# A change to a kernel

A Trainium2 kernel in raw Bass. Each change is traced through the code before it is run; then its result is given, and at the end why.

## The inputs

From the reference program:

~~~python
kernel_name = 'mk_adaln_d1_jaxref_r8_d61b3a'
_drawn_inputs = setup_inputs
def setup_inputs(seed: int=0):
    np.random.seed(seed)
    _w = jnp.asarray
    def _L0_attn_setup():
        import jax, jax.numpy as jnp
        import numpy as np
        INFTY_APPROX = 1e+30
        ROTARY_BASE = 10000.0
        ATTN_SCALE = 1.0 / 128.0
        def rope(x):
            T, D = (x.shape[-2], x.shape[-1])
            half = D // 2
            pos = jnp.arange(T, dtype=jnp.float32)[:, None]
            freqs = jnp.power(ROTARY_BASE, -jnp.arange(half, dtype=jnp.float32) / half)[None, :]
            rad = pos * freqs
            cos = jnp.cos(rad).astype(x.dtype)
            sin = jnp.sin(rad).astype(x.dtype)
            even, odd = jnp.split(x, 2, axis=-1)
            r_even = even * cos - odd * sin
            r_odd = even * sin + odd * cos
            return jnp.concatenate([r_even, r_odd], axis=-1)
        key = jax.random.key(seed)
        ks = jax.random.split(key, 5)
        B, T, M, H, D = (2, 256, 256, 16, 128)
        stddev = M ** (-0.5)
        return {'x': jax.random.normal(ks[0], (B, T, M), dtype=jnp.float32), 'wq': stddev * jax.random.normal(ks[1], (M, H, D), dtype=jnp.float32), 'wk': stddev * jax.random.normal(ks[2], (M, H, D), dtype=jnp.float32), 'wv': stddev * jax.random.normal(ks[3], (M, H, D), dtype=jnp.float32), 'wo': stddev * jax.random.normal(ks[4], (H, D, M), dtype=jnp.float32)}
    _L0_attn_in = _L0_attn_setup()
    def _L0_ffn_setup():
        import jax, jax.numpy as jnp
        import numpy as np
        B, S, H, E, K, I = (2, 128, 256, 32, 8, 96)
        key = jax.random.key(seed)
        ks = jax.random.split(key, 5)
        scaled = lambda k, shp, fan: jax.random.normal(k, shp, jnp.float32) * fan ** (-0.5)
        return {'hidden_states': jax.random.normal(ks[0], (B, S, H), jnp.float32), 'router_w': scaled(ks[1], (E, H), H), 'w_gate': scaled(ks[2], (E, H, I), H), 'w_up': scaled(ks[3], (E, H, I), H), 'w_down': scaled(ks[4], (E, I, H), I)}
    _L0_ffn_in = _L0_ffn_setup()
    _L0_c = _w((lambda *s: np.random.randn(*s).astype(np.float32) * 0.05)(4, 256))
    _L0_wmod = _w((lambda *s: np.random.randn(*s).astype(np.float32) * 0.05)(256, 6 * 256) * 256 ** (-0.5))
    _d = {'L0_attn_x': _L0_attn_in['x'], 'L0_attn_wq': _L0_attn_in['wq'], 'L0_attn_wk': _L0_attn_in['wk'], 'L0_attn_wv': _L0_attn_in['wv'], 'L0_attn_wo': _L0_attn_in['wo'], 'L0_ffn_router_w': _L0_ffn_in['router_w'], 'L0_ffn_w_gate': _L0_ffn_in['w_gate'], 'L0_ffn_w_up': _L0_ffn_in['w_up'], 'L0_ffn_w_down': _L0_ffn_in['w_down'], 'L0_c': _L0_c, 'L0_wmod': _L0_wmod}
    _x0 = _d['L0_attn_x']
    _d['L0_attn_x'] = jax.random.normal(jax.random.fold_in(jax.random.key(seed), 1), (4, 512, 256), dtype=_x0.dtype)
    del _x0
    return _d
def setup_inputs(seed=0):
    import zlib
    import numpy as np
    out = dict(_drawn_inputs(seed))
    spreads = {}
    factors = {'L0_attn_wq': 7.871, 'L0_attn_wk': 7.798}
    for name, (base, spread) in spreads.items():
        noise = np.random.default_rng([zlib.crc32(name.encode()), seed]).standard_normal(out[name].shape)
        drawn = base * np.exp(spread * noise) if base else spread * noise
        out[name] = jnp.asarray(drawn.astype(out[name].dtype))
    for name, factor in factors.items():
        out[name] = (out[name] * factor).astype(out[name].dtype)
    return out
~~~

## The kernel

This version passes the check below. Parts that the changes do not touch are left out, as marked.

~~~python
import numpy as np
import concourse.bass as bass
from concourse import mybir
from contextlib import ExitStack
F32 = mybir.dt.float32
F32R = mybir.dt.float32r
BF16 = mybir.dt.bfloat16
ALU = mybir.AluOpType
ACT = mybir.ActivationFunctionType
AX = mybir.AxisListType
P = 128
B, T, M = 4, 512, 256
H, D = 16, 128
E, I, TOPK = 32, 96, 8
N = B * T
NT = N // P
TB = T // P
C = M // P
HEADS = B * H
PAIRS = H // 2
PER_PAIR = 2 * B
LOOPS = PAIRS - 1
FIRST = 3
CH = E * I // P
STEPS = CH * B
GROUP = 3
PER_GROUP = GROUP * B
GROUPS = CH // GROUP
FIRST_STEP = PER_GROUP + 3
EPS = 1e-5
KS = 3 * E
QB = [3, 2, 1, 0]
SA, CA, GA, SB_, CB, GB = range(6)
Y_CREDIT = 4
ADD_CREDIT = 1
def build(nc, x, xT, cT, wmod, rwT, rope, ident, identb, maskb, selb, wqk, wv, wo, wgu, wd, outT):
    ctx = ExitStack()
    with ctx:
        def sb(name, shape, dt=F32):
            return ctx.enter_context(nc.sbuf_tensor(name, shape, dt))
        def sem(name):
            return ctx.enter_context(nc.semaphore(name))
        accT = sb("accT", [P, C, N])
# ... lines 44 to 61 left out
        h_f = sb("h_f", [P, 4, T])
# ... lines 63 to 66 left out
        def ab(name, shape, dt=F32):
            return att.enter_context(nc.sbuf_tensor(name, shape, dt))
# ... lines 69 to 108 left out
        sil = sb("sil", [P, 2, T])
        silw = sb("silw", [P, 2, T])
        hv = sb("hv", [P, 2, T])
        hv_hi = sb("hv_hi", [P, 2, T], F32R)
        hv_lo = sb("hv_lo", [P, 2, T], F32R)
        PS = ctx.enter_context(nc.psum_tensor("PS", [P, 8, T], F32))
# ... lines 115 to 127 left out
        ld_sel = sem("ld_sel")
# ... lines 129 to 142 left out
        h_ready = sem("h_ready")
        h_hi = sem("h_hi")
        h_lo = sem("h_lo")
# ... lines 146 to 171 left out
        x1_measured = sem("x1_measured")
        x1_copied = sem("x1_copied")
# ... lines 174 to 181 left out
        wlo_e = sem("wlo_e")
        g_done = sem("g_done")
        wb_done = sem("wb_done")
        u_done = sem("u_done")
        down_done = sem("down_done")
        sil_done = sem("sil_done")
        silw_done = sem("silw_done")
        hv_done = sem("hv_done")
        hv_hi_done = sem("hv_hi_done")
        hv_lo_done = sem("hv_lo_done")
        y_added = sem("y_added")
        block = ctx.enter_context(nc.Block())
        def reach(eng, s, v):
            if not isinstance(v, int) or v > 0:
                eng.wait_ge(s, v)
        def place(s):
            return (s % GROUP, s // GROUP) if s < PER_GROUP else ((s // B) % GROUP, s % B)
        def x1_bank(u):
            return (0, 1, 0, 1, 2, 3, 6, 7)[u]
        def h2_bank(i):
            return (0, 1, 4, 5, 5, 5, 5, 5)[i]
        def cols(b):
            return slice(b * T, (b + 1) * T)
# ... lines 205 to 247 left out
        def _(pe):
# ... lines 249 to 252 left out
            def modulation(q0, q1):
# ... lines 254 to 257 left out
                last.then_inc(mod_done, 1)
            def turn_h(i, bank):
                b, c = divmod(i % (B * C), C)
                pe.wait_ge(normed_x, NT * (i // (B * C)) + (b + 1) * TB)
                for t in range(TB):
                    last = nc.tensor.transpose(PS[:, bank, t * P:(t + 1) * P],
                                               xn[:, b * TB + t, c * P:(c + 1) * P], id_f[:, :])
                last.then_inc(ln_turned, 1)
            def turn_x1(u):
                for i in range(2 * u, 2 * u + 2):
                    for c in range(C):
                        o = (i % 2) * M + c * P
                        last = nc.tensor.transpose(PS[:, x1_bank(u), o:o + P], accT[:, c, i * P:(i + 1) * P], id_f[:, :])
                last.then_inc(x1_turned, 1)
# ... lines 272 to 303 left out
            def head(base, s, last_heads=False):
                m = base + s
                par = s % 2
                def score(o):
                    qb = QB[o]
                    w = max(qb + 1, 2) * P
                    if o == 0:
                        pe.wait_ge(rot_lo_done, m * 2 + 2)
                    reach(pe, exped, m * 4 + (o - 1) if not isinstance(m, int) or m * 4 + o - 1 > 0 else 0)
                    q = slice(qb * P, (qb + 1) * P)
                    mm3(Sp[:, o % 2, 0:w], rot_hi[:, par, 0, q], rot_lo[:, par, 0, q],
                        rot_hi[:, par, 1, 0:w], rot_lo[:, par, 1, 0:w], 0, 2)
                    nc.tensor.matmul(Sp[:, o % 2, q], id_b[:, :], mask_b[:, :],
                                     start=False, stop=True).then_inc(scored, 1)
# ... lines 318 to 328 left out
                def qk(k):
                    if not more:
                        return
                    if k == 0 and nxt < 2:
                        pe.wait_ge(wlo_qk, base // 4 + ((s + 1) // 4 + nj + 1) if isinstance(base, int)
                                   else pair * 2 + ((s + 1) // PER_PAIR * 2 + nj + 1))
                    if k == 0 and nj == 0 and isinstance(m, int) and m < PER_PAIR and nb > 0:
                        pe.wait_ge(h_lo, (nb + 1) * C)
                    pe.wait_ge(roped, m * 2 + (k + 1))
                    proj_qk(nj, nb, k)
                pair = base_pair[0]
                if s in (1, 2) and isinstance(m, int):
                    i = (s + 1) * C
                    pe.wait_ge(v_out, s + 2)
                    turn_h(i, 7)
                qk(0)
                score(0)
                if s in (1, 2) and isinstance(m, int):
                    pe.wait_ge(h_ready, i + 1)
                    turn_h(i + 1, 7)
                if last_heads and s == HEADS - 1:
                    pe.wait_ge(added, HEADS - 4 + ADD_CREDIT)
                    pe.wait_ge(roped, 2 * HEADS)
                    turn_x1(0)
                    turn_x1(1)
                score(1)
                qk(1)
                score(2)
                if last_heads and s == HEADS - 1:
                    for u in range(2, 4):
                        pe.wait_ge(x1_measured, u - 1)
                        pe.wait_ge(x1_copied, u - 1)
                        turn_x1(u)
                if not isinstance(m, int) or m >= 1:
                    pe.wait_ge(pt_out, m * 4)
# ... lines 364 to 369 left out
                if not last_heads or s < HEADS - 2:
                    v = (s + 2) % PER_PAIR
                    if v == 0:
                        pe.wait_ge(wlo_v, (s + 2) // PER_PAIR + 1 if isinstance(base, int) else pair + ((s + 2) // PER_PAIR + 1))
                    if not isinstance(m, int) or m >= 3:
                        pe.wait_ge(added, m + (ADD_CREDIT - 2))
                    if isinstance(m, int) and m <= 2:
                        pe.wait_ge(h_lo, 2 * C)
                        pe.wait_ge(h_ready, (m + 2) * C)
                    if isinstance(m, int) and m == 2:
                        pe.wait_ge(h_lo, 3 * C)
                    pe.wait_ge(v_out, m + 2)
                    proj_v(v // 2, v % 2)
# ... lines 383 to 387 left out
                turn(3)
            def y_stage(y, s, pair, last_heads=False):
                if s % PER_PAIR == 0:
                    pe.wait_ge(wlo_o, s // PER_PAIR + 1 if isinstance(y, int) else pair + (s // PER_PAIR + 1))
                pe.wait_ge(ao_lo_done, y + (2 - s % 2))
                pe.wait_ge(added, y + ADD_CREDIT)
                pe.wait_ge(v_out, min(y + 5, HEADS) if isinstance(y, int) else y + 5)
                proj_o((s // 2) % 2, s % 2)
            base_pair = [0]
            pe.sem_inc(projected, Y_CREDIT)
            pe.wait_ge(h_lo, C)
            pe.wait_ge(wlo_qk, 1)
            proj_qk(0, 0, 0)
            proj_qk(0, 0, 1)
            for i in range(C, 2 * C):
                pe.wait_ge(h_ready, i - 1)
                turn_h(i, 4 + i % 2)
            pe.wait_ge(wlo_v, 1)
# ... lines 406 to 409 left out
            proj_v(0, 1)
            pe.wait_ge(h_ready, 2 * C)
            pe.wait_ge(ld_mask, 32)
            for m in range(FIRST):
                head(0, m)
            pe.wait_ge(h_lo, B * C)
            with pe.Fori(0, LOOPS) as p:
                base_pair[0] = p
# ... lines 418 to 432 left out
            def logits(half):
                pe.wait_ge(h2_ready, 2 * C * (half + 1))
                pe.wait_ge(ld_router, 16)
                for i in range(NT // 2):
                    tok = slice((half * NT // 2 + i) * P, (half * NT // 2 + i + 1) * P)
                    for c in range(C):
                        last = nc.tensor.matmul(PS[:, 5, i * E:(i + 1) * E], h2_f[:, c, tok], rw_sb[:, c, :],
                                                start=(c == 0), stop=(c == C - 1))
                last.then_inc(logits_done, 1)
            def turn_w(half):
                pe.wait_ge(w_split, half + 1)
                wps = PS[:, 5, :].bitcast(BF16)
                for i in range(NT // 2):
                    last = nc.tensor.transpose(wps[0:KS, i * P:(i + 1) * P],
                                               w_b[:, half * NT // 2 + i].rearrange("p s e -> p (s e)"), id_b[:, :])
                last.then_inc(wT_done, 1)
# ... lines 449 to 453 left out
            logits(0)
            def gate_up(j, b, k, t):
                bank = (0 if k == 0 else 2) + t % 2
                for c in range(C):
                    last = mm3(PS[:, bank], gu_hi[:, j, c, k], gu_lo[:, j, c, k],
                               hT_hi[:, c, cols(b)], hT_lo[:, c, cols(b)], c, C)
                return last
# ... lines 461 to 465 left out
            def select(base, s, grp):
                t = base + s
                j, b = place(s)
                if isinstance(base, int):
                    chunk = j if s < PER_GROUP else s // B
                    sel = sel_b[:, chunk * P:(chunk + 1) * P]
                else:
                    sel = sel_b[:, bass.ds(grp * (GROUP * P) + (s // B) * P, P)]
                bank = 4 + s % 2 if s >= PER_GROUP else 4
                if s < PER_GROUP:
                    pe.wait_ge(wT_ready, b // 2 + 1)
                reach(pe, silw_done, t if s <= PER_GROUP else t - 1)
                nc.tensor.matmul(PS[:, bank], sel, wT_b[:, cols(b)], start=True, stop=True).then_inc(wb_done, 1)
            def step(base, s, grp):
                t = base + s
                j, b = place(s)
                if s >= PER_GROUP and b == 0:
                    pe.wait_ge(wlo_e, grp + (s // B + 1) if isinstance(base, int) else grp * GROUP + (s // B + 1))
                reach(pe, sil_done, t - 1)
                gate_up(j, b, 0, s).then_inc(g_done, 1)
                if s >= PER_GROUP:
                    select(base, s, grp)
                else:
                    after_gate(s)
                reach(pe, hv_done, t - 1)
                gate_up(j, b, 1, s).then_inc(u_done, 1)
                if s >= PER_GROUP:
                    down_stage(t - 1, s - 1)
            def down_stage(t, s):
                pe.wait_ge(hv_lo_done, t + 1)
                reach(pe, y_added, t)
                down(place(s)[0], s % 2)
            def turn_h2_late(i):
                reach(pe, h2_ready, i if i > 2 * C else 0)
                turn_h(B * C + i, h2_bank(i))
            def after_gate(t):
                if t == 2:
                    pe.wait_ge(wT_ready, 1)
                    turn_h2_late(4)
                if t == 3:
                    turn_h2_late(7)
                if t == 6:
                    turn_w(1)
            def after_up(t):
                if t == 2:
                    turn_h2_late(5)
            def after_down(t):
                if t == 2:
                    turn_h2_late(6)
                if t == 3:
                    logits(1)
            pe.wait_ge(h_lo, B * C + C)
            for t in range(2):
                pe.wait_ge(wlo_e, t + 1)
                pe.wait_ge(x1_copied, t + 5)
                step(0, t, 0)
            turn_w(0)
            pe.wait_ge(ld_sel, 16)
            select(0, 0, 0)
            select(0, 1, 0)
            pe.wait_ge(x1_copied, NT // 2)
            down_stage(0, 0)
            for t in range(2, PER_GROUP):
                if t == 2:
                    pe.wait_ge(wlo_e, GROUP)
                if t % GROUP == 0:
                    pe.wait_ge(h_lo, B * C + C * (t // GROUP + 1))
                step(0, t, 0)
                after_up(t)
                select(0, t, 0)
                down_stage(t - 1, t - 1)
                after_down(t)
            for t in range(PER_GROUP, FIRST_STEP):
                step(0, t, 0)
            with pe.Fori(0, GROUPS - 2) as g:
                for s in range(FIRST_STEP, FIRST_STEP + PER_GROUP):
                    step(g * PER_GROUP, s, g)
            for t in range(FIRST_STEP + (GROUPS - 2) * PER_GROUP, STEPS):
                step(0, t, 0)
            down_stage(STEPS - 1, STEPS - 1)
        @block.scalar
        def _(act):
# ... lines 548 to 561 left out
            def h_high(b):
                for c in range(C):
                    i = b * C + c
                    act.wait_ge(h_ready, i + 1)
                    nc.scalar.activation(hT_hi[:, c, cols(b)], h_f[:, i % 4], ACT.Copy).then_inc(h_hi, 1)
            def deviation(n, t0, t1):
                act.wait_ge(var_ready, n)
                nc.scalar.activation(std[:, t0:t1], std[:, t0:t1], ACT.Sqrt).then_inc(std_ready, 1)
# ... lines 570 to 576 left out
            def split_e(j, n, used):
                act.wait_ge(ld_e[j], n)
                reach(act, down_done, used)
                nc.scalar.activation(gu_hi[:, j], raw_gu[:, j], ACT.Copy)
                nc.scalar.activation(d_hi[:, j], raw_d[:, j], ACT.Copy).then_inc(whi_e, 1)
            def v_copy(v, s):
                act.wait_ge(v_done, v + 1)
                if not isinstance(v, int) or v >= 4:
                    act.wait_ge(pv_done, v - (2 + s % 2))
                nc.scalar.activation(vals[:, (s // 2) % 2, 2 * (s % 2):2 * (s % 2) + 2, :],
                                     VYp.rearrange("p (t d) -> p t d", t=2), ACT.Copy).then_inc(v_out, 1)
            def head(base, s, pair, last_heads=False):
                m = base + s
                par = s % 2
                def exp(o):
                    qb = QB[o]
                    w = (qb + 1) * P
                    act.wait_ge(maxed, m * 4 + (o + 1))
                    reach(act, turned, m * 4 + (o - 3) if not isinstance(m, int) or m > 0 else 0)
                    nc.scalar.activation(prob[:, qb, 0:w], Sp[:, o % 2, 0:w], ACT.Exp, bias=negmax[:, par, o:o + 1],
                                         accum_out=rowsum[:, par, o:o + 1]).then_inc(exped, 1)
# ... lines 598 to 626 left out
                if not isinstance(m, int) or m >= 1:
                    out_high(m - 1, s - 1)
                pt_copy(0)
                if last_heads and s == HEADS - 1:
                    copy_x1(2)
                    copy_x1(3)
                if not last_heads or s < HEADS - 2:
                    v_copy(m + 2, s + 2)
                exp(3)
                pt_copy(1)
                if more:
                    rot_high(m + 1, s + 1, 1)
                pt_copy(2)
                pt_copy(3)
                if last_heads and s == HEADS - 2:
                    act.wait_ge(qk_done, 2 * HEADS)
                    act.wait_ge(v_done, HEADS)
                    act.wait_ge(wlo_o, PAIRS)
                    split_e(0, 32, 0)
# ... lines 646 to 648 left out
            def copy_x1(u):
                act.wait_ge(x1_measured, u + 1)
                nc.scalar.activation(xn[:, 2 * u:2 * u + 2, :],
                                     PS[:, x1_bank(u)].rearrange("p (t m) -> p t m", t=2),
                                     ACT.Copy).then_inc(x1_copied, 1)
            def rot_high(h, s, k):
                act.wait_ge(rotated, h * 2 + (k + 1))
                reach(act, scored, h * 4 - 4 if not isinstance(h, int) or h > 1 else 0)
                nc.scalar.activation(rot_hi[:, s % 2, k], rot_f[:, k], ACT.Copy).then_inc(rot_hi_done, 1)
            def out_high(h, s):
                act.wait_ge(pv_done, h + 1)
                act.wait_ge(projected, h + (Y_CREDIT - 2 - s % 2))
                nc.scalar.activation(ao_hi[:, (s // 2) % 2, s % 2, :], Op, ACT.Copy).then_inc(ao_hi_done, 1)
# ... lines 662 to 664 left out
            v_copy(1, 1)
            h_high(1)
            for m in range(FIRST):
                head(0, m, 0)
            with act.Fori(0, LOOPS) as p:
                for s in range(FIRST, FIRST + PER_PAIR):
                    head(p * PER_PAIR, s, p)
            for s in range(FIRST + LOOPS * PER_PAIR, HEADS):
                head(0, s, 0, last_heads=True)
            deviation(3, 0, NT // 2)
            out_high(HEADS - 1, HEADS - 1)
            def modulate(i):
                b, c = divmod(i, C)
                act.wait_ge(ln_turned, B * C + i + 1)
                nc.scalar.activation(h2_f[:, c, cols(b)], PS[:, h2_bank(i)], ACT.Identity,
                                     bias=mod[:, SB_ * C + c, b:b + 1],
                                     scale=mod[:, CB * C + c, b:b + 1]).then_inc(h2_ready, 1)
            def high2(i):
                b, c = divmod(i, C)
                act.wait_ge(h2_ready, i + 1)
                nc.scalar.activation(hT_hi[:, c, cols(b)], h2_f[:, c, cols(b)], ACT.Copy).then_inc(h_hi, 1)
            def router_exp(half):
                act.wait_ge(shifted, half + 1)
                t = slice(half * NT // 2, (half + 1) * NT // 2)
                nc.scalar.activation(ex[:, t, :], logit[:, t, :], ACT.Exp).then_inc(ex_done, 1)
            def silu(t, s):
                act.wait_ge(g_done, t + 1)
                reach(act, silw_done, t - 1)
                nc.scalar.activation(sil[:, s % 2], PS[:, s % 2], ACT.Silu).then_inc(sil_done, 1)
            def high(t, s):
                act.wait_ge(hv_done, t + 1)
                reach(act, down_done, t - 1)
                nc.scalar.activation(hv_hi[:, s % 2], hv[:, s % 2], ACT.Copy).then_inc(hv_hi_done, 1)
            def step(base, s, grp, end=False):
                t = base + s
                silu(t, s)
                high(t, s)
                q = s // B + 2
                if s >= PER_GROUP and s % B == 1 and not (end and q >= CH):
                    split_e(q % GROUP, grp * 32 + 32 * (q // GROUP + 1), base + (s - 1))
# ... lines 705 to 710 left out
            for i in range(C, 2 * C):
                modulate(i)
            for i in range(C, 2 * C):
                high2(i)
            router_exp(0)
            copy_x1(6)
            copy_x1(7)
            deviation(4, NT // 2, NT)
            for t in range(PER_GROUP):
                if t == 4:
                    router_exp(1)
                silu(t, t)
                if t == 2:
                    modulate(4)
                    modulate(5)
                if t == 3:
                    modulate(7)
                high(t, t)
                if t == 2:
                    modulate(6)
                if t in (3, 4):
                    high2(2 * t - 2)
                    high2(2 * t - 1)
                if t in (10, 11):
                    split_e(t - 10, 64, t)
            for t in range(PER_GROUP, FIRST_STEP):
                step(0, t, 0)
            with act.Fori(0, GROUPS - 2) as g:
                for s in range(FIRST_STEP, FIRST_STEP + PER_GROUP):
                    step(g * PER_GROUP, s, g)
            for t in range(FIRST_STEP + (GROUPS - 2) * PER_GROUP, STEPS):
                step(0, t, 0, end=True)
        @block.vector
        def _(dve):
# ... lines 745 to 749 left out
            def measure(t, src):
                return nc.vector.bn_stats(stats[:, t, :], src)
            def variances(t0, t1):
                for t in range(t0, t1):
                    last = nc.vector.bn_aggr(meanvar[:, t, :], stats[:, t, :])
                settle(last)
                nc.vector.tensor_scalar(std[:, t0:t1], meanvar[:, t0:t1, 1], EPS, None, ALU.add).then_inc(var_ready, 1)
            def inverses(n, t0, t1):
                dve.wait_ge(std_ready, n)
                settle(nc.vector.reciprocal(rstd[:, t0:t1], std[:, t0:t1]))
            def norm(t0, t1):
                for t in range(t0, t1):
                    nc.vector.tensor_scalar(xn[:, t, :], xn[:, t, :], meanvar[:, t, 0:1], rstd[:, t:t + 1],
                                            ALU.subtract, ALU.mult).then_inc(normed_x, 1)
            def modulate(i):
                b, c = divmod(i, C)
                dve.wait_ge(ln_turned, i + 1)
                reach(dve, h_lo, i - 3)
                bank = 4 + i % 2 if i < 2 * C else 7
                nc.vector.tensor_scalar(h_f[:, i % 4], PS[:, bank], mod[:, CA * C + c, b:b + 1],
                                        mod[:, SA * C + c, b:b + 1], ALU.mult, ALU.add).then_inc(h_ready, 1)
            def batch_stats(b):
                dve.wait_ge(ld_x[b], 16)
# ... lines 773 to 793 left out
            def rope_cos(h, s, k):
                dve.wait_ge(qk_done, h * 2 + (k + 1))
                reach(dve, rotated, h * 2 + (k - 1) if not isinstance(h, int) or h > 0 else 0)
                nc.vector.tensor_tensor(cosx[:, k], QKp[:, k], rope_sb[:, k], ALU.mult)
            def rope_sin(h, s, k):
                nc.vector.tensor_tensor(sinx[0:64, k], QKp[64:128, k], rope_sb[64:128, 2 + k], ALU.mult)
                nc.vector.tensor_tensor(sinx[64:128, k], QKp[0:64, k], rope_sb[0:64, 2 + k],
                                        ALU.mult).then_inc(roped, 1)
            def out_low(h, s):
                dve.wait_ge(ao_hi_done, h + 1)
                u, j = (s // 2) % 2, s % 2
                nc.vector.tensor_tensor(ao_lo[:, u, j, :], Op, ao_hi[:, u, j, :].bitcast(F32),
                                        ALU.subtract).then_inc(ao_lo_done, 1)
            def add_y(y, s):
                b, c = (s // 2) % B, s % 2
                dve.wait_ge(projected, y + (1 + Y_CREDIT))
                nc.vector.scalar_tensor_tensor(accT[:, c, cols(b)], VYp, gate[:, 0, c, b:b + 1], accT[:, c, cols(b)],
                                               ALU.mult, ALU.add).then_inc(added, 1)
            def measure_x1(u):
                dve.wait_ge(x1_turned, u + 1)
                for t in range(2 * u, 2 * u + 2):
                    last = measure(t, PS[:, x1_bank(u), (t % 2) * M:(t % 2 + 1) * M])
                last.then_inc(x1_measured, 1)
            def head(base, s, last_heads=False):
                m = base + s
                par = s % 2
                def row_max(o):
                    w = (QB[o] + 1) * P
                    dve.wait_ge(scored, m * 4 + (o + 1))
                    nc.vector.tensor_reduce(negmax[:, par, o:o + 1], Sp[:, o % 2, 0:w], AX.X, ALU.max,
                                            negate=True).then_inc(maxed, 1)
                def scale(o):
                    qb = QB[o]
                    w = (qb + 1) * P
                    dve.wait_ge(exped, m * 4 + (o + 1))
                    nc.vector.reciprocal(rinv[:, par, o:o + 1], rowsum[:, par, o:o + 1]).then_inc(inverted, 1)
                    dve.wait_ge(inverted, m * 4 + (o + 1))
                    nc.vector.tensor_scalar(prob[:, qb, 0:w], prob[:, qb, 0:w], rinv[:, par, o:o + 1], None,
                                            ALU.mult).then_inc(scaled, 1)
                more = not last_heads or s < HEADS - 1
                if not isinstance(m, int) or m >= 3:
                    add_y(m - 3, s - 3)
                first_norm = isinstance(m, int) and m in (1, 2)
                if first_norm:
                    modulate((m + 1) * C)
                if more:
                    rope_cos(m + 1, s + 1, 0)
                row_max(0)
                if first_norm:
                    modulate((m + 1) * C + 1)
                if last_heads and s == HEADS - 1:
                    for u in range(2):
                        measure_x1(u)
                if more:
                    rope_sin(m + 1, s + 1, 0)
                row_max(1)
                scale(0)
                row_max(2)
                if last_heads and s == HEADS - 1:
                    for u in range(2, 4):
                        measure_x1(u)
                if more:
                    rope_cos(m + 1, s + 1, 1)
                    rope_sin(m + 1, s + 1, 1)
                scale(1)
                scale(2)
                if not isinstance(m, int) or m >= 1:
                    out_low(m - 1, s - 1)
                row_max(3)
                scale(3)
            dve.sem_inc(added, ADD_CREDIT)
            dve.wait_ge(ld_rope, 16)
            for k in range(2):
                rope_cos(0, 0, k)
                rope_sin(0, 0, k)
            for i in range(C, 2 * C):
# ... lines 870 to 886 left out
            settle(nc.vector.tensor_scalar(gabs[:, :], gabs[:, :], 0.25, None, ALU.max))
            nc.vector.tensor_tensor(gate[:, :], gabs[:, :], gsign[:, :], ALU.mult).then_inc(mod_ready, 1)
            for m in range(1, FIRST):
                head(0, m)
            dve.wait_ge(mod_ready, 2)
            dve.wait_ge(ld_acc, 16)
            with dve.Fori(0, LOOPS) as p:
                for s in range(FIRST, FIRST + PER_PAIR):
                    head(p * PER_PAIR, s)
            for s in range(FIRST + LOOPS * PER_PAIR, HEADS):
                head(0, s, last_heads=True)
            dve.wait_ge(x1_measured, NT // 4)
            variances(0, NT // 2)
            add_y(HEADS - 3, HEADS - 3)
            out_low(HEADS - 1, HEADS - 1)
            inverses(3, 0, NT // 2)
            dve.wait_ge(x1_copied, NT // 4)
            norm(0, NT // 2)
            add_y(HEADS - 2, HEADS - 2)
            measure_x1(4)
            measure_x1(5)
            add_y(HEADS - 1, HEADS - 1)
            def router_shift(half):
                dve.wait_ge(logits_done, half + 1)
                t = slice(half * NT // 2, (half + 1) * NT // 2)
                lg = PS[:, 5, 0:NT // 2 * E].rearrange("p (i e) -> p i e", e=E)
                settle(nc.vector.tensor_reduce(lmax[:, t], lg, AX.X, ALU.max))
                nc.vector.tensor_tensor(logit[:, t, :], lg, lmax[:, t].unsqueeze(2).to_broadcast([P, NT // 2, E]),
                                        ALU.subtract).then_inc(shifted, 1)
            def router_top(half):
                dve.wait_ge(ex_done, half + 1)
                t = slice(half * NT // 2, (half + 1) * NT // 2)
                for i in range(half * NT // 2, (half + 1) * NT // 2):
                    last = nc.vector.max(top[:, i, :], ex[:, i, :])
                settle(last)
                for i in range(half * NT // 2, (half + 1) * NT // 2):
                    last = nc.vector.match_replace(out=rest[:, i, :], in_to_replace=top[:, i, :],
                                                   in_values=ex[:, i, :], imm_value=0.0)
                settle(last)
                settle(nc.vector.tensor_tensor(w_f[:, t, :], ex[:, t, :], rest[:, t, :], ALU.subtract))
                settle(nc.vector.tensor_reduce(wsum[:, t], w_f[:, t, :], AX.X, ALU.add))
                settle(nc.vector.reciprocal(winv[:, t], wsum[:, t]))
            def router_weights(half):
                t = slice(half * NT // 2, (half + 1) * NT // 2)
                settle(nc.vector.tensor_tensor(w_f[:, t, :], w_f[:, t, :],
                                               winv[:, t].unsqueeze(2).to_broadcast([P, NT // 2, E]), ALU.mult))
                settle(nc.vector.tensor_copy(w_b[:, t, 0, :], w_f[:, t, :]))
                settle(nc.vector.tensor_tensor(w_r[:, t, :], w_f[:, t, :], w_b[:, t, 0, :], ALU.subtract))
                settle(nc.vector.tensor_copy(w_b[:, t, 1, :], w_r[:, t, :]))
                nc.vector.tensor_tensor(w_b[:, t, 2, :], w_r[:, t, :], w_b[:, t, 1, :],
                                        ALU.subtract).then_inc(w_split, 1)
            def router_out(half):
                dve.wait_ge(wT_done, half + 1)
                nc.vector.tensor_copy(wT_b[:, half * N // 2:(half + 1) * N // 2],
                                      PS[0:KS, 5, :].bitcast(BF16)).then_inc(wT_ready, 1)
            def weigh(t, s):
                dve.wait_ge(sil_done, t + 1)
                dve.wait_ge(wb_done, t + 1)
                nc.vector.tensor_tensor(silw[:, s % 2], PS[:, 4 + s % 2 if s >= PER_GROUP else 4], sil[:, s % 2], ALU.mult).then_inc(silw_done, 1)
            def times_up(t, s):
                dve.wait_ge(u_done, t + 1)
                dve.wait_ge(silw_done, t + 1)
                reach(dve, hv_lo_done, t - 1)
                nc.vector.tensor_tensor(hv[:, s % 2], PS[:, 2 + s % 2], silw[:, s % 2], ALU.mult).then_inc(hv_done, 1)
            def add_down(t, s):
                b = place(s)[1]
                dve.wait_ge(down_done, t + 1)
                for c in range(C):
                    last = nc.vector.scalar_tensor_tensor(accT[:, c, cols(b)], PS[:, 6 + c], gate[:, 1, c, b:b + 1],
                                                          accT[:, c, cols(b)], ALU.mult, ALU.add)
                last.then_inc(y_added, 1)
            def step(base, s):
                t = base + s
                weigh(t, s)
                times_up(t, s)
                if isinstance(t, int) and t == 5:
                    router_weights(1)
                if not isinstance(t, int) or t >= 1:
                    add_down(t - 1, s - 1)
            router_shift(0)
            measure_x1(6)
            measure_x1(7)
            dve.wait_ge(x1_measured, NT // 2)
            variances(NT // 2, NT)
            router_top(0)
            router_weights(0)
            inverses(4, NT // 2, NT)
            dve.wait_ge(x1_copied, NT // 2)
            norm(NT // 2, NT - TB)
            router_out(0)
            for t in range(FIRST_STEP):
                if t == 6:
                    router_out(1)
                step(0, t)
                if t == 0:
                    norm(NT - TB, NT)
                if t == 3:
                    router_shift(1)
                if t == 4:
                    router_top(1)
            with dve.Fori(0, GROUPS - 2) as g:
                for s in range(FIRST_STEP, FIRST_STEP + PER_GROUP):
                    step(g * PER_GROUP, s)
            for t in range(FIRST_STEP + (GROUPS - 2) * PER_GROUP, STEPS):
                step(0, t)
            add_down(STEPS - 1, STEPS - 1)
        @block.gpsimd
        def _(pool):
            def low(dst, src, hi):
                return nc.gpsimd.tensor_tensor(dst, src, hi.bitcast(F32), ALU.subtract)
            def low_qk(j, n):
                pool.wait_ge(whi_qk, n)
                low(qk_lo[:, j], raw_qk[:, j], qk_hi[:, j]).then_inc(wlo_qk, 1)
            def low_v(n):
                pool.wait_ge(whi_v, n)
                low(v_lo[:, :, :], raw_v[:, :, :], v_hi[:, :, :]).then_inc(wlo_v, 1)
            def low_o(n):
                pool.wait_ge(whi_o, n)
                low(o_lo[:, :, :], raw_o[:, :, :], o_hi[:, :, :]).then_inc(wlo_o, 1)
            def h_low(b, r=0):
                for c in range(C):
                    i = b * C + c
                    pool.wait_ge(h_hi, B * C * r + i + 1)
                    src = h_f[:, i % 4] if r == 0 else h2_f[:, c, cols(b)]
                    low(hT_lo[:, c, cols(b)], src, hT_hi[:, c, cols(b)]).then_inc(h_lo, 1)
            low_qk(0, 1)
            h_low(0)
            low_v(1)
            def rotate(h, s, k):
                pool.wait_ge(roped, h * 2 + (k + 1))
                nc.gpsimd.tensor_tensor(rot_f[:, k], cosx[:, k], sinx[:, k], ALU.add).then_inc(rotated, 1)
                pool.wait_ge(rot_hi_done, h * 2 + (k + 1))
                low(rot_lo[:, s % 2, k], rot_f[:, k], rot_hi[:, s % 2, k]).then_inc(rot_lo_done, 1)
            def head(base, s, pair, last_heads=False):
                m = base + s
                nl = s // PER_PAIR
                r = s % PER_PAIR
                if not last_heads:
                    if r == 6:
                        low_v(pair + (nl + 2))
                        low_qk(0, pair * 2 + (2 * nl + 3))
                    if r == 7:
                        low_qk(1, pair * 2 + (2 * nl + 4))
                if r == 2:
                    low_o(pair + (nl + 1))
                if isinstance(m, int) and m in (1, 2):
                    h_low(m + 1)
                if not last_heads or s < HEADS - 1:
                    rotate(m + 1, s + 1, 0)
                    rotate(m + 1, s + 1, 1)
# ... lines 1037 to 1042 left out
            with pool.Fori(0, LOOPS) as p:
                for s in range(FIRST, FIRST + PER_PAIR):
                    head(p * PER_PAIR, s, p)
            for s in range(FIRST + LOOPS * PER_PAIR, HEADS):
                head(0, s, 0, last_heads=True)
            def low_e(j, n):
                pool.wait_ge(whi_e, n)
                low(gu_lo[:, j], raw_gu[:, j], gu_hi[:, j])
                low(d_lo[:, j], raw_d[:, j], d_hi[:, j]).then_inc(wlo_e, 1)
            def step(base, s, grp, end=False):
                t = base + s
                pool.wait_ge(hv_hi_done, t + 1)
                low(hv_lo[:, s % 2], hv[:, s % 2], hv_hi[:, s % 2]).then_inc(hv_lo_done, 1)
                q = s // B + 2
                if s >= PER_GROUP and s % B == 1 and not (end and q >= CH):
                    low_e(q % GROUP, grp * GROUP + (q + 1))
            for q in range(GROUP):
                low_e(q, q + 1)
            h_low(0, 1)
            h_low(1, 1)
            for t in range(PER_GROUP):
                step(0, t, 0)
                if t in (3, 4):
                    h_low(t - 1, 1)
                if t in (10, 11):
                    low_e(t - 10, t - 6)
            for t in range(PER_GROUP, FIRST_STEP):
                step(0, t, 0)
            with pool.Fori(0, GROUPS - 2) as g:
                for s in range(FIRST_STEP, FIRST_STEP + PER_GROUP):
                    step(g * PER_GROUP, s, g)
            for t in range(FIRST_STEP + (GROUPS - 2) * PER_GROUP, STEPS):
                step(0, t, 0, end=True)
def kernel(L0_attn_x, L0_attn_wq, L0_attn_wk, L0_attn_wv, L0_attn_wo, L0_ffn_router_w,
# ... lines 1077 to 1095 left out
    arrays = {
# ... lines 1097 to 1105 left out
        "selb": np.tile(np.repeat(np.eye(E), I, axis=1), (3, 1)).astype(bf),
# ... lines 1107 to 1114 left out
    aps = [nc.dram_tensor(k, v.shape, mybir.dt.from_np(v.dtype), kind="ExternalInput").ap() for k, v in arrays.items()]
    outT = nc.dram_tensor("outT", (P, C, N), F32, kind="ExternalOutput").ap()
# ... lines 1117 to 1121 left out
~~~

## The check

Each version is built for the chip and then run in the instruction-level simulator with its race detector on. The run must end, and the outputs must be finite and agree with the reference within bounds. A version can fail by a data race, a semaphore race, a deadlock, NaN or inf, wrong values, a read of memory that it has not written, or a refusal by the build. The simulator fills memory that was never written with NaN and refuses most reads of bytes that still belong to an earlier tile. The race detector takes semaphore waits and drains, with what follows from them, as order. Queue order serves between TensorE's matmuls and transposes, except in the row-tile case below; on another engine it does not order a compute instruction's write after an earlier compute instruction's read, whatever the distance. It also counts as data races, when nothing orders them, two engines on one PSUM bank and 32-partition quadrant, reads included; two matmuls from different row tiles of one tiling mode into one bank and quadrant; and two Pool instructions in which different Q7 cores both read or both write the same 16 partitions, the cores being counted from each operand's start partition. A wait on an engine's compute instruction covers its earlier compute instructions. Most reads of SBUF or PSUM bytes last written under another tensor's name are refused, padding included.

## Change 1, to the kernel above

~~~diff
--- before.py
+++ after.py
@@ -31,6 +31,7 @@
 KS = 3 * E
 QB = [3, 2, 1, 0]
 SA, CA, GA, SB_, CB, GB = range(6)
+WEIGHED = {3: [0], 4: [1], 5: [2], 6: [3], 7: [4], 8: [5], 9: [6, 7, 8], 10: [9, 10], 11: [11]}
 Y_CREDIT = 4
 ADD_CREDIT = 1
 def build(nc, x, xT, cT, wmod, rwT, rope, ident, identb, maskb, selb, wqk, wv, wo, wgu, wd, outT):
@@ -342,15 +343,15 @@
                     pe.wait_ge(v_out, s + 2)
                     turn_h(i, 7)
                 qk(0)
-                score(0)
-                if s in (1, 2) and isinstance(m, int):
-                    pe.wait_ge(h_ready, i + 1)
-                    turn_h(i + 1, 7)
                 if last_heads and s == HEADS - 1:
                     pe.wait_ge(added, HEADS - 4 + ADD_CREDIT)
                     pe.wait_ge(roped, 2 * HEADS)
                     turn_x1(0)
                     turn_x1(1)
+                score(0)
+                if s in (1, 2) and isinstance(m, int):
+                    pe.wait_ge(h_ready, i + 1)
+                    turn_h(i + 1, 7)
                 score(1)
                 qk(1)
                 score(2)
@@ -474,23 +475,22 @@
                 bank = 4 + s % 2 if s >= PER_GROUP else 4
                 if s < PER_GROUP:
                     pe.wait_ge(wT_ready, b // 2 + 1)
-                reach(pe, silw_done, t if s <= PER_GROUP else t - 1)
+                if s <= PER_GROUP:
+                    reach(pe, hv_done, t)
+                else:
+                    pe.wait_ge(silw_done, t - 1)
                 nc.tensor.matmul(PS[:, bank], sel, wT_b[:, cols(b)], start=True, stop=True).then_inc(wb_done, 1)
             def step(base, s, grp):
                 t = base + s
                 j, b = place(s)
-                if s >= PER_GROUP and b == 0:
+                if b == 0:
                     pe.wait_ge(wlo_e, grp + (s // B + 1) if isinstance(base, int) else grp * GROUP + (s // B + 1))
                 reach(pe, sil_done, t - 1)
                 gate_up(j, b, 0, s).then_inc(g_done, 1)
-                if s >= PER_GROUP:
-                    select(base, s, grp)
-                else:
-                    after_gate(s)
-                reach(pe, hv_done, t - 1)
+                select(base, s, grp)
+                pe.wait_ge(hv_done, t - 1)
                 gate_up(j, b, 1, s).then_inc(u_done, 1)
-                if s >= PER_GROUP:
-                    down_stage(t - 1, s - 1)
+                down_stage(t - 1, s - 1)
             def down_stage(t, s):
                 pe.wait_ge(hv_lo_done, t + 1)
                 reach(pe, y_added, t)
@@ -498,43 +498,41 @@
             def turn_h2_late(i):
                 reach(pe, h2_ready, i if i > 2 * C else 0)
                 turn_h(B * C + i, h2_bank(i))
-            def after_gate(t):
-                if t == 2:
+            for t in range(PER_GROUP):
+                j, b = place(t)
+                if t < GROUP:
+                    pe.wait_ge(wlo_e, t + 1)
+                if j == 0:
+                    pe.wait_ge(h_lo, B * C + C * (b + 1))
+                reach(pe, sil_done, t - 1)
+                gate_up(j, b, 0, t).then_inc(g_done, 1)
+                if t == 3:
+                    turn_w(0)
+                if t == 9:
+                    turn_w(1)
+                if t < 2:
+                    pe.wait_ge(x1_copied, t + 5)
+                reach(pe, silw_done, t - 1)
+                gate_up(j, b, 1, t).then_inc(u_done, 1)
+                if t == 4:
                     pe.wait_ge(wT_ready, 1)
                     turn_h2_late(4)
-                if t == 3:
+                if t == 5:
+                    turn_h2_late(6)
+                for u in WEIGHED.get(t, []):
+                    if u == 0:
+                        pe.wait_ge(ld_sel, 16)
+                    select(0, u, 0)
+                    if u == 1:
+                        pe.wait_ge(x1_copied, NT // 2)
+                    if u > 0:
+                        down_stage(u - 1, u - 1)
+                if t == 4:
+                    turn_h2_late(5)
+                if t == 5:
                     turn_h2_late(7)
                 if t == 6:
-                    turn_w(1)
-            def after_up(t):
-                if t == 2:
-                    turn_h2_late(5)
-            def after_down(t):
-                if t == 2:
-                    turn_h2_late(6)
-                if t == 3:
                     logits(1)
-            pe.wait_ge(h_lo, B * C + C)
-            for t in range(2):
-                pe.wait_ge(wlo_e, t + 1)
-                pe.wait_ge(x1_copied, t + 5)
-                step(0, t, 0)
-            turn_w(0)
-            pe.wait_ge(ld_sel, 16)
-            select(0, 0, 0)
-            select(0, 1, 0)
-            pe.wait_ge(x1_copied, NT // 2)
-            down_stage(0, 0)
-            for t in range(2, PER_GROUP):
-                if t == 2:
-                    pe.wait_ge(wlo_e, GROUP)
-                if t % GROUP == 0:
-                    pe.wait_ge(h_lo, B * C + C * (t // GROUP + 1))
-                step(0, t, 0)
-                after_up(t)
-                select(0, t, 0)
-                down_stage(t - 1, t - 1)
-                after_down(t)
             for t in range(PER_GROUP, FIRST_STEP):
                 step(0, t, 0)
             with pe.Fori(0, GROUPS - 2) as g:
@@ -633,6 +631,8 @@
                 if not last_heads or s < HEADS - 2:
                     v_copy(m + 2, s + 2)
                 exp(3)
+                if last_heads and s == HEADS - 1:
+                    deviation(3, 0, NT // 2)
                 pt_copy(1)
                 if more:
                     rot_high(m + 1, s + 1, 1)
@@ -671,7 +671,6 @@
                     head(p * PER_PAIR, s, p)
             for s in range(FIRST + LOOPS * PER_PAIR, HEADS):
                 head(0, s, 0, last_heads=True)
-            deviation(3, 0, NT // 2)
             out_high(HEADS - 1, HEADS - 1)
             def modulate(i):
                 b, c = divmod(i, C)
@@ -717,20 +716,18 @@
             copy_x1(7)
             deviation(4, NT // 2, NT)
             for t in range(PER_GROUP):
-                if t == 4:
+                if t in (5, 6):
+                    high2(2 * t - 6)
+                    high2(2 * t - 5)
+                if t == 7:
                     router_exp(1)
                 silu(t, t)
-                if t == 2:
-                    modulate(4)
-                    modulate(5)
-                if t == 3:
-                    modulate(7)
-                high(t, t)
-                if t == 2:
-                    modulate(6)
-                if t in (3, 4):
-                    high2(2 * t - 2)
-                    high2(2 * t - 1)
+                if t in (4, 5):
+                    modulate(2 * t - 4)
+                for u in WEIGHED.get(t, []):
+                    high(u, u)
+                if t in (4, 5):
+                    modulate(2 * t - 3)
                 if t in (10, 11):
                     split_e(t - 10, 64, t)
             for t in range(PER_GROUP, FIRST_STEP):
@@ -838,12 +835,12 @@
                     modulate((m + 1) * C)
                 if more:
                     rope_cos(m + 1, s + 1, 0)
+                if last_heads and s == HEADS - 1:
+                    for u in range(2):
+                        measure_x1(u)
                 row_max(0)
                 if first_norm:
                     modulate((m + 1) * C + 1)
-                if last_heads and s == HEADS - 1:
-                    for u in range(2):
-                        measure_x1(u)
                 if more:
                     rope_sin(m + 1, s + 1, 0)
                 row_max(1)
@@ -857,6 +854,9 @@
                     rope_sin(m + 1, s + 1, 1)
                 scale(1)
                 scale(2)
+                if last_heads and s == HEADS - 1:
+                    dve.wait_ge(x1_measured, NT // 4)
+                    variances(0, NT // 2)
                 if not isinstance(m, int) or m >= 1:
                     out_low(m - 1, s - 1)
                 row_max(3)
@@ -895,13 +895,11 @@
                     head(p * PER_PAIR, s)
             for s in range(FIRST + LOOPS * PER_PAIR, HEADS):
                 head(0, s, last_heads=True)
-            dve.wait_ge(x1_measured, NT // 4)
-            variances(0, NT // 2)
             add_y(HEADS - 3, HEADS - 3)
-            out_low(HEADS - 1, HEADS - 1)
             inverses(3, 0, NT // 2)
             dve.wait_ge(x1_copied, NT // 4)
             norm(0, NT // 2)
+            out_low(HEADS - 1, HEADS - 1)
             add_y(HEADS - 2, HEADS - 2)
             measure_x1(4)
             measure_x1(5)
@@ -939,15 +937,24 @@
                 dve.wait_ge(wT_done, half + 1)
                 nc.vector.tensor_copy(wT_b[:, half * N // 2:(half + 1) * N // 2],
                                       PS[0:KS, 5, :].bitcast(BF16)).then_inc(wT_ready, 1)
-            def weigh(t, s):
+            def times_weight(t, s):
                 dve.wait_ge(sil_done, t + 1)
                 dve.wait_ge(wb_done, t + 1)
-                nc.vector.tensor_tensor(silw[:, s % 2], PS[:, 4 + s % 2 if s >= PER_GROUP else 4], sil[:, s % 2], ALU.mult).then_inc(silw_done, 1)
+                nc.vector.tensor_tensor(silw[:, s % 2], PS[:, 4 + s % 2], sil[:, s % 2], ALU.mult).then_inc(silw_done, 1)
             def times_up(t, s):
                 dve.wait_ge(u_done, t + 1)
                 dve.wait_ge(silw_done, t + 1)
+                dve.wait_ge(hv_lo_done, t - 1)
+                nc.vector.tensor_tensor(hv[:, s % 2], PS[:, 2 + s % 2], silw[:, s % 2], ALU.mult).then_inc(hv_done, 1)
+            def up_first(t):
+                dve.wait_ge(sil_done, t + 1)
+                dve.wait_ge(u_done, t + 1)
+                nc.vector.tensor_tensor(h_f[:, t % 4], PS[:, 2 + t % 2], sil[:, t % 2], ALU.mult).then_inc(silw_done, 1)
+            def weight_after(t):
+                dve.wait_ge(silw_done, t + 1)
+                dve.wait_ge(wb_done, t + 1)
                 reach(dve, hv_lo_done, t - 1)
-                nc.vector.tensor_tensor(hv[:, s % 2], PS[:, 2 + s % 2], silw[:, s % 2], ALU.mult).then_inc(hv_done, 1)
+                nc.vector.tensor_tensor(hv[:, t % 2], PS[:, 4], h_f[:, t % 4], ALU.mult).then_inc(hv_done, 1)
             def add_down(t, s):
                 b = place(s)[1]
                 dve.wait_ge(down_done, t + 1)
@@ -957,33 +964,41 @@
                 last.then_inc(y_added, 1)
             def step(base, s):
                 t = base + s
-                weigh(t, s)
+                times_weight(t, s)
                 times_up(t, s)
-                if isinstance(t, int) and t == 5:
-                    router_weights(1)
-                if not isinstance(t, int) or t >= 1:
-                    add_down(t - 1, s - 1)
+                add_down(t - 1, s - 1)
             router_shift(0)
             measure_x1(6)
             measure_x1(7)
             dve.wait_ge(x1_measured, NT // 2)
             variances(NT // 2, NT)
             router_top(0)
+            up_first(0)
             router_weights(0)
-            inverses(4, NT // 2, NT)
-            dve.wait_ge(x1_copied, NT // 2)
-            norm(NT // 2, NT - TB)
+            up_first(1)
             router_out(0)
-            for t in range(FIRST_STEP):
+            for t in range(2, PER_GROUP):
+                if t == 9:
+                    router_out(1)
+                up_first(t)
+                if t == 7:
+                    router_top(1)
+                for u in WEIGHED.get(t, []):
+                    weight_after(u)
+                    if u > 0:
+                        add_down(u - 1, u - 1)
+                if t == 3:
+                    inverses(4, NT // 2, NT)
+                    dve.wait_ge(x1_copied, NT // 2)
+                    norm(NT // 2, NT - TB)
+                if t == 4:
+                    norm(NT - TB, NT)
                 if t == 6:
-                    router_out(1)
+                    router_shift(1)
+                if t == 8:
+                    router_weights(1)
+            for t in range(PER_GROUP, FIRST_STEP):
                 step(0, t)
-                if t == 0:
-                    norm(NT - TB, NT)
-                if t == 3:
-                    router_shift(1)
-                if t == 4:
-                    router_top(1)
             with dve.Fori(0, GROUPS - 2) as g:
                 for s in range(FIRST_STEP, FIRST_STEP + PER_GROUP):
                     step(g * PER_GROUP, s)
@@ -1049,21 +1064,24 @@
                 pool.wait_ge(whi_e, n)
                 low(gu_lo[:, j], raw_gu[:, j], gu_hi[:, j])
                 low(d_lo[:, j], raw_d[:, j], d_hi[:, j]).then_inc(wlo_e, 1)
+            def hv_low(t, s):
+                pool.wait_ge(hv_hi_done, t + 1)
+                low(hv_lo[:, s % 2], hv[:, s % 2], hv_hi[:, s % 2]).then_inc(hv_lo_done, 1)
             def step(base, s, grp, end=False):
                 t = base + s
-                pool.wait_ge(hv_hi_done, t + 1)
-                low(hv_lo[:, s % 2], hv[:, s % 2], hv_hi[:, s % 2]).then_inc(hv_lo_done, 1)
+                hv_low(t, s)
                 q = s // B + 2
-                if s >= PER_GROUP and s % B == 1 and not (end and q >= CH):
+                if s % B == 1 and not (end and q >= CH):
                     low_e(q % GROUP, grp * GROUP + (q + 1))
             for q in range(GROUP):
                 low_e(q, q + 1)
             h_low(0, 1)
             h_low(1, 1)
             for t in range(PER_GROUP):
-                step(0, t, 0)
-                if t in (3, 4):
-                    h_low(t - 1, 1)
+                if t in (5, 6):
+                    h_low(t - 3, 1)
+                for u in WEIGHED.get(t, []):
+                    hv_low(u, u)
                 if t in (10, 11):
                     low_e(t - 10, t - 6)
             for t in range(PER_GROUP, FIRST_STEP):
~~~

### Trace

1. The hunks in order:
 - `WEIGHED` is a new table: it maps trip t to the units u whose weighting and high/low split run there.
 - PE last head: `turn_x1(0)`, `turn_x1(1)` (banks 0, 1) move before `score(0)`.
 - PE `select`: early units wait `hv_done`, not `silw_done`. `step` loses its early branches.
 - PE first 12 trips are rewritten: gate, up, then delayed select/down, with `turn_w`, late turns and `logits(1)` (bank 5) moved.
 - ACT: `deviation(3,...)` moves into head 63. `high`, `high2`, `modulate` and `router_exp(1)` are delayed.
 - DVE: `measure_x1(0..1)` and `variances` move earlier, and `out_low(63)` moves after `norm(0, 8)`. New `up_first` writes `h_f[:, t % 4]`; new `weight_after` writes `hv`.
 - Pool: `hv_low` follows `WEIGHED`, and `h_low(2..3, 1)` run at t=5, 6.

2. Last head: can PE and DVE block each other? PE waits `added` >= 61, met by credit 1 plus `add_y(0..59)`, the last in DVE head 62. `roped` 128 also comes from head 62. DVE head 63 starts with `add_y(60)`, which needs the proj_o of unit 60. The call site of `y_stage` is left out. The old order already needed it before `row_max(0)`, hence before PE `score(2)`, and no printed line of head 63 issues it before then, so it lies ahead of both positions. `measure_x1(0)` then finds `x1_turned` 1. No cycle.

3. `variances(0, 8)` waits `x1_measured` 4. PE's turns 2 and 3 follow `score(2)` and need `x1_copied` 1 and 2. DVE has already passed `scale(2)`, so exp(2) is behind it. The lines placing `copy_x1(0)` and `(1)` are left out, but those copies need only the earlier measures. `deviation(3,...)` follows `exp(3)`, which waits `row_max(3)`, itself after `variances`. The counts keep the order 3, 4.

4. `out_low(63)` after `norm(0, 8)`: norm needs `std_ready` 3 and `x1_copied` 4, both from ACT head 63, and nothing from `ao_lo_done` 64. `out_high(63)` is ACT's next work. So there is no deadlock. Could PE overwrite Op on the strength of `normed_x`, which formerly followed `out_low(63)`? The bank of Op and the PE tail are left out. Banks 0, 1 hold the QK products freed by `roped`, and bank 7 is tied to V/Y. `h2_bank(2)`, `(3)` are 4, 5. This cannot be settled from printed lines; no printed line shows a collision.

5. New use of `h_f`. First write, `up_first(0)`: are old readers finished? It waits `u_done` 1, and PE at t=0 waited `h_lo` >= 8+2, past all eight attention-phase reads on Pool. Those in turn followed `h_hi`. Slot and name are the tensor's own; 4 slots of T fit `[P, 4, T]`.

6. Reuse of `h_f`: `up_first(4)` overwrites slot 0, read by `weight_after(0)` on the same engine, and queue order does not order that. It waits `sil_done` 5. ACT issues `silu(4)` after `high(0)` at t=3, which waited `hv_done` 1. Closed. Middle: `up_first(8)` against `weight_after(4)`, via `high(4)` at t=7. Last: `up_first(10)` and `(11)` against units 6 and 7, both in `high` at t=9. The read-after-write is closed by `dve.wait_ge(silw_done, t + 1)`.

7. PSUM of gate, up and select. Gate t waits `sil_done` t-1, freeing bank t%2; at t=0, `h_lo` 10 covers modulation of banks 0, 1. Up t waits `silw_done` t-1, and `up_first(t-2)` was the reader of bank 2+t%2; t=0, 1 wait `x1_copied` 5, 6. `select(u)` on bank 4 waits `hv_done` u, so `weight_after(u-1)` has read it. Bank 4's older content was read before `logits(0)`, which waited `h2_ready` 4. The first `down` waits `x1_copied` 8 for banks 6, 7.

8. Bank 5. At t=3 `turn_w(0)` waits `w_split` 1. DVE needs only `up_first(0)` first, with `u_done` 1 available. `router_out(0)` then gives `wT_ready` 1, before `turn_h2_late(4)`. That needs `normed_x` 28, from `norm(8, 12)` at DVE t=3. Turn 5 waits `h2_ready` 5, turn 6 waits 6 and `normed_x` 32 (norm at DVE t=4), turn 7 waits 7. `logits(1)` waits 8. `turn_w(1)` at t=9 waits `w_split` 2, after `router_shift(1)` read the logits.

9. Does this interleaving stall? At t=4 PE turns 4, then select(1), down(0), then turn 5. ACT does `modulate(4)`, `high(1)`, `modulate(5)`. DVE does `weight_after(1)`, `add_down(0)`, norm. At t=5 ACT's `high2(4)`, `(5)` feed Pool `h_low(2, 1)` ahead of `hv_low(2)`. PE gate 6 needs `h_lo` 14, available. `high2(6)`, `(7)` at t=6 follow `modulate(7)`; gate 9 needs 16. `router_exp(1)` at t=7 needs `shifted` 2, issued by DVE at the end of t=6 after PE's `logits(1)`.

10. Trip 9 has three units. `router_out(1)` waits `wT_done` 2, which PE gives after gate 9 and before up 9; up 9 needs only `silw_done` 8. Then PE runs select 6, down 5, select 7, down 6, select 8, down 7, and DVE runs weight 6, add 5, weight 7, add 6, weight 8, add 7. Down 6 needs `hv_lo_done` 7 and `y_added` 6, both available; add 6 gives 7 for down 7. The same pattern holds at t=10.

11. `hv` reuse: `weight_after(t)` waits `hv_lo_done` t-1, which follows ACT's high(t-2) too. `hv_hi` is guarded by `down_done` t-1, and `hv_lo` through `hv_hi_done`. `add_down(1)` on the same columns as `add_down(0)` follows `down_done` 2, which PE issued after `y_added` 1.

12. Weight refill: `split_e(0, 64, 10)` waits `down_done` 10, the last use of j=0 (unit 9), issued at PE t=10. `split_e(1, 64, 11)` waits 11, unit 10, at PE t=11. Unit 11 is downed in step 12, and `split_e(2,...)` at s=13 waits 12.

13. Handover: step 12 `select` waits `hv_done` 12 on bank 4; step 13 uses bank 5 after `wT_ready` 2; step 14 waits `silw_done` 13, the reader of bank 4. `times_up(12)` waits `hv_lo_done` 11. Each of `silw_done`, `hv_done` and `wb_done` has risen by 12. `step` is called with s >= 12 only, so the removed `s >= PER_GROUP` guards lose nothing.

14. Operands: the Trainium skill's VectorE page allows PSUM reads; `up_first` and `weight_after` take one PSUM input and one SBUF input each and write fp32 to SBUF. The product (up·silu)·weight differs only by rounding.

15. The riskiest new access is `h_f` slot reuse, closed by `dve.wait_ge(sil_done, t + 1)` through ACT's order. The residue is the unseen PE tail around Op. The forecast is a pass.

Verdict before the run: it passes the check (chance of passing: 82 in 100).

### Result

The version passed the check.

## Why change 1 passed

A near version deadlocked:

~~~text
DeadlockException: Deadlock detected!
simulate(): machine quiescent with 46 timeline(s) still parked — deadlock:
  core 0 I-1789: parked on SemWait { wait: SyncWait { sync_type: semaphore, id: 126, ant_name: Some("normed_x"), wait_mode: sem_ge_imm, wait_value: Some(20), wait_reg: None }, receive_overhead_ns: 29 }
  core 0 I-3729: parked on SemWait { wait: SyncWait { sync_type: semaphore, id: 127, ant_name: Some("ln_turned"), wait_mode: sem_ge_imm, wait_value: Some(9), wait_reg: None }, receive_overhead_ns: 8 }
[cut]
~~~

From that version to this one:

~~~diff
--- before.py
+++ after.py
@@ -632,4 +632,6 @@
                     v_copy(m + 2, s + 2)
                 exp(3)
+                if last_heads and s == HEADS - 1:
+                    deviation(3, 0, NT // 2)
                 pt_copy(1)
                 if more:
~~~

The likeliest place to break is the moved `deviation(3, 0, NT // 2)`. The change deletes ACT's call after the heads and puts one after `exp(3)` in head 63. DVE's `variances(0, NT // 2)` runs before `row_max(3)`, so `var_ready` is supplied ahead of the call, and `inverses(3, 0, NT // 2)` gets its `std_ready` 3 before `norm`.

The near version has neither call. The next increment of `std_ready` on ACT is `deviation(4, NT // 2, NT)`, which stands behind the modulations. `modulate(0)` would wait `ln_turned` 8+0+1 = 9, which is the parked I-3729. PE's `turn_h(8, ...)` waits `normed_x` 16·1+1·4 = 20, the parked I-1789. DVE would stand at `std_ready` 3, so `norm(0, NT // 2)` never raises `normed_x` above 16. DVE's own park is in the cut part of the message, so that link is likely, though both shown values fit it exactly.

The rule comes from the code: every `wait_ge` needs enough increments that do not sit behind it.

The other risk, reuse of `h_f`, holds: `up_first(t)` waits `sil_done` t+1, and `silu(t)` follows `high(t-4)`, which waited `hv_done` t-3.

The trace in hindsight. The forecast was right. Step 3 decided the point that the near version tests: it places `deviation(3,...)` after `exp(3)`, finds `variances` ahead of `row_max(3)`, and keeps the counts 3 then 4. Step 4 names `std_ready` 3 as what `norm` needs. Neither says what hangs without the call. Steps 5, 6 and 11 close the buffer reuse, and steps 7 to 10 the banks and the interleaving.

Steps 2, 3 and 4 rested partly on left-out lines: the `y_stage` call in the heads, `copy_x1(0)` and `(1)`, and the bank of `Op` with the PE tail. The pass settles those doubts for the simulator's checks only; a run on the chip is not run.

To carry over. When a semaphore-producing call is moved between program points, confirm that it still occurs exactly once, that its own input is produced before its new place, and that no increment which the wait it feeds needs sits behind that wait.
